# A change to a kernel

A Trainium2 kernel in raw Bass. Each change is traced through the code before it is run; then its result is given, and at the end why.

## The inputs

The reference program's inputs, by name, type and shape:

~~~text
x: float32 [6250, 256]
src: int32 [206250]
dst: int32 [206250]
edge_attr_3: float32 [206250, 3]
L0_gnn_W: float32 [256, 256]
L0_gnn_a_src: float32 [8, 32]
L0_gnn_a_dst: float32 [8, 32]
L0_gnn_edge_W: float32 [256, 3]
L0_gnn_edge_b: float32 [256]
L0_gnn_bias: float32 [256]
L0_mix_Wqkv: float32 [768, 256]
L0_mix_bqkv: float32 [768]
L0_mix_Wproj: float32 [256, 256]
L0_mix_bproj: float32 [256]
L0_mix_temperature: float32 [1, 8, 1, 1]
L0_ffn_Wr: float32 [256, 8]
L0_ffn_br: float32 [8]
L0_ffn_W1: float32 [8, 256, 256]
L0_ffn_b1: float32 [8, 256]
L0_ffn_g1: float32 [8, 256]
L0_ffn_be1: float32 [8, 256]
L0_ffn_m1: float32 [8, 256]
L0_ffn_v1: float32 [8, 256]
L0_ffn_W2: float32 [8, 256, 256]
L0_ffn_b2: float32 [8, 256]
L0_ffn_g2: float32 [8, 256]
L0_ffn_be2: float32 [8, 256]
L0_ffn_m2: float32 [8, 256]
L0_ffn_v2: float32 [8, 256]
L0_ffn_Wo: float32 [8, 256, 256]
L0_ffn_bo: float32 [8, 256]
~~~

## The kernel

This version passes the check below. Parts that the changes do not touch are left out, as marked.

~~~python
import numpy as np
import concourse.bass as bass
import concourse.mybir as mybir
from contextlib import ExitStack
F32 = mybir.dt.float32
BF16 = mybir.dt.bfloat16
I32 = mybir.dt.int32
ALU = mybir.AluOpType
ACT = mybir.ActivationFunctionType
AX = mybir.AxisListType.X
P = 128
C = 256
H = 8
HD = C // H
EXPERTS = 8
LN_EPS = 1e-5
NORM_EPS = 1e-12
BN_EPS = 1e-3
# ... lines 19 to 25 left out
VE = HD + 1
SRC_W = H * VE
# ... lines 28 to 31 left out
TG = 2
GE = TG * P
WN = P // 2
# ... lines 35 to 38 left out
def wait(eng, sem, value):
    if not (isinstance(value, int) and value <= 0):
        eng.wait_ge(sem, value)
def ready(eng, sem, k, u, inc=1):
    wait(eng, sem[u], inc * (k + 1))
def freed(eng, sem, k, u, inc=1):
    wait(eng, sem[u], inc * k)
def before(eng, sem, k, u, inc=1):
# ... lines 47 to 60 left out
def skewed(eng, n, ahead, body):
    def two(k):
        ahead(2 * k + 1, k, 1)
        body(2 * k, k, 0)
        ahead(2 * k + 2, k + 1, 0)
        body(2 * k + 1, k, 1)
    ahead(0, 0, 0)
    half = (n - 1) // 2
    turns(eng, half, two)
    if n % 2 == 0:
        ahead(n - 1, half, 1)
        body(n - 2, half, 0)
        body(n - 1, half, 1)
    else:
        body(n - 1, half, 0)
# ... lines 76 to 101 left out
def staggered(eng, n, ring, lead, ahead, body):
    def turn(k, end=ring):
        for u in range(ring):
            if u + lead < end:
                ahead(k * ring + u + lead, k + (u + lead) // ring, (u + lead) % ring)
            body(k * ring + u, k, u)
# ... lines 108 to 114 left out
class Kit:
    def __init__(self, nc, stack, tag=""):
        self.nc, self.stack, self.tag, self.sems = nc, stack, tag, []
    def sb(self, name, shape, dt=F32):
        return self.stack.enter_context(self.nc.sbuf_tensor(self.tag + name, shape, dt))
    def ps(self, name, shape, dt=F32):
        return self.stack.enter_context(self.nc.psum_tensor(self.tag + name, shape, dt))
    def sem(self, name):
        self.sems.append(self.nc.alloc_semaphore(self.tag + name))
        return self.sems[-1]
# ... lines 125 to 127 left out
    def sem2(self, name, slots=2):
        return [self.sem(f"{name}_{u}") for u in range(slots)]
def row(d, i):
    return d[bass.ds(i, 1)]
def stage_constants(nc, dims, ins, keep):
    NT, N = dims["NT"], dims["N"]
    with ExitStack() as st:
# ... lines 135 to 137 left out
        stats = s.sb("stats", [P, NT, 6])
        t0 = s.sb("t0", [P, NT])
        t1 = s.sb("t1", [P, NT])
        mean = s.sb("mean", [P, NT])
        var = s.sb("var", [P, NT])
# ... lines 143 to 145 left out
        ps_b = s.ps("ps_b", [1, C])
# ... lines 147 to 150 left out
        NX = 7
        XB = NT // NX
        x_in = [s.sem(f"x_in{b}") for b in range(NX)]
        w_in = s.sem("w_in")
# ... lines 155 to 158 left out
        stats_made = s.sem("stats_made")
        step = s.sem("step")
        var_made = s.sem("var_made")
        std_made = s.sem("std_made")
# ... lines 163 to 203 left out
                def link(ins_):
                    n[0] += 1
                    ins_.then_inc(step, 1)
                    dve.wait_ge(step, n[0])
# ... lines 208 to 240 left out
                link(nc.vector.scalar_tensor_tensor(out=keep["nmr"][:], in0=mean[:], scalar=-1.0, in1=keep["rstd"][:],
                                                    op0=ALU.mult, op1=ALU.mult))
        s.free()
def stage_heads(nc, dims, ins, keep, scr):
    NT = dims["NT"]
    R = 4
    V, A, PE = nc.vector, nc.scalar, nc.tensor
    with ExitStack() as st:
        s = Kit(nc, st, "h_")
        xn = s.sb("xn", [P, R, C])
# ... lines 251 to 254 left out
        ps_t = [s.ps(f"ps_t{u}", [P, 2, P]) for u in range(R)]
        ps_h = [s.ps(f"ps_h{u}", [P, 512]) for u in range(R)]
        xn_made = s.sem("xn_made")
# ... lines 258 to 268 left out
        with nc.Block() as block:
            @block.vector
            def _(dve):
                V.memset(keep["ones3"][:], 1.0)
                def normalise(i):
                    wait(dve, xt_done, i - R + 1)
                    V.tensor_scalar(xn[:, i % R, :], keep["x_all"][:, i, :], keep["rstd"][:, i:i + 1], keep["nmr"][:, i:i + 1],
                                    ALU.mult, ALU.add).then_inc(xn_made, 1)
# ... lines 277 to 297 left out
            def _(act):
                def put(i):
                    act.wait_ge(xt_done, i + 1)
                    A.copy(keep["xnT"][:, :, i * P:(i + 1) * P], ps_t[i % R][:]).then_inc(xnT_made, 1)
# ... lines 302 to 318 left out
            def _(pe):
                def turn(i):
                    pe.wait_ge(xn_made, i + 1)
                    wait(pe, xnT_made, i - R + 1)
                    for c in range(2):
                        last = PE.transpose(ps_t[i % R][:, c, :], xn[:, i % R, c * P:(c + 1) * P], keep["ident"][:])
                    last.then_inc(xt_done, 1)
# ... lines 326 to 354 left out
def stage_kv(nc, dims, ins, keep, scr):
    NT, N = dims["NT"], dims["N"]
    V, A, PE = nc.vector, nc.scalar, nc.tensor
    RF, TD = 4, 2 * TG
    NA = dims["NA"]
    RL, GL = HD + 1 + HD, HD + 1
    HH = H // 2
    with ExitStack() as st:
# ... lines 363 to 370 left out
        zeros = s.sb("zeros", [P, 512])
# ... lines 372 to 378 left out
        ps_g = [s.ps(f"ps_g{c}", [P, 512]) for c in range(2)]
# ... lines 380 to 382 left out
        ps_t = s.ps("ps_t", [P, 2, P])
# ... lines 384 to 409 left out
        with nc.Block() as block:
# ... lines 411 to 465 left out
            def _(pe):
# ... lines 467 to 480 left out
                def turn(i):
                    pe.wait_ge(q_made, i + 1)
                    wait(pe, qT_made, i)
                    for c in range(2):
                        last = PE.transpose(ps_t[:, c, :], qs[:, i % 2, c * P:(c + 1) * P], keep["ident"][:])
                    last.then_inc(qt_done, 1)
# ... lines 487 to 535 left out
            def _(dve):
                V.memset(kp[:, :, :, KO - 1:KO], 1.0)
                V.memset(zeros[:], 0.0).then_inc(set_up, 1)
                V.tensor_scalar(nhalf[:], keep["ident"][:], -0.5, None, ALU.mult).then_inc(half_made, 1)
# ... lines 540 to 549 left out
                def invert(i):
                    u = i % 2
                    dve.wait_ge(f_raw, i + 1)
                    V.reciprocal(fac[:, u, :], fac[:, u, :]).then_inc(fac_made, 1)
                    if i == NT - 1:
                        dve.wait_ge(fac_made, NT)
                        V.tensor_scalar(fac[:, u, :], fac[:, u, :], keep["in_range"][:, 0:1], None, ALU.mult).then_inc(masked, 1)
# ... lines 557 to 641 left out
def stage_mix(nc, dims, ins, keep, scr):
    NT, N, NP, NA = dims["NT"], dims["N"], dims["NP"], dims["NA"]
    SB = 7
    NS = NT // SB
    W = SB * P // 2
# ... lines 647 to 650 left out
    V, A, PE = nc.vector, nc.scalar, nc.tensor
    qT = keep["qT"]
    with ExitStack() as st:
# ... lines 654 to 657 left out
        pq = s.sb("pq", [P, W])
# ... lines 659 to 667 left out
        ps_n = [s.ps(f"ps_n{u}", [P, 512]) for u in range(2)]
# ... lines 669 to 699 left out
        with nc.Block() as block:
# ... lines 701 to 797 left out
            def _(dve):
                def quadratic(u):
# ... lines 800 to 813 left out
                    V.reciprocal(den[:], den[:]).then_inc(den_inv, 1)
                def invert(u):
                    dve.wait_ge(den_inv, u + 1)
                    wait(dve, rd_made, u)
                    V.tensor_copy(rows_d[:], den[:].unsqueeze(2).to_broadcast([P, M, HD])).then_inc(rows_made, 1)
                    dve.wait_ge(rows_made, u + 1)
                    wait(dve, yn_made, u - 1)
                    V.transpose(rd[:, u % 2, :], rows_d[:].rearrange("p m i -> p (m i)")).then_inc(rd_made, 1)
                def divide(u):
                    hb, c = u // 2, u % 2
                    dve.wait_ge(weighed, 4 * u + 4)
                    dve.wait_ge(rd_made, u + 1)
                    wait(dve, o_done, SB * (hb // 2 - 1))
                    V.scalar_tensor_tensor(out=ynT[:, hb // 2 % 2, c, hb % 2 * W:(hb % 2 + 1) * W], in0=ps_n[u % 2][:, 0:W], scalar=keep["v0"][:, c:c + 1],
                                           in1=rd[:, u % 2, :], op0=ALU.add, op1=ALU.mult).then_inc(yn_made, 1)
                def residual(i):
                    sb, t = i // SB, i % SB
                    dve.wait_ge(o_done, i + 1)
                    dve.wait_ge(x_in[sb % 2], 16 * (sb // 2 + 1))
                    V.tensor_tensor(xr[:, sb % 2, t, :], ps_o[:, 0:C], xr[:, sb % 2, t, :], ALU.add).then_inc(res_made, 1)
# ... lines 834 to 847 left out
    NT = -(-N // P)
# ... lines 849 to 855 left out
def lay_out(a):
    a = {n: np.asarray(v) for n, v in a.items()}
    N, E = a["x"].shape[0], a["src"].shape[0]
    d = plan_dims(N, E)
    NT, T = d["NT"], d["T"]
# ... lines 861 to 898 left out
    o["temp"] = a["L0_mix_temperature"].reshape(H)
    dst = np.full(T * GE, 1 << 20, np.int32)
    dst[:E] = a["dst"]
    src = np.zeros(T * GE, np.int32)
    src[:E] = a["src"]
    prev = np.full(T * GE, -1, np.int32)
    prev[1:] = dst[:-1]
    o["dst_rows"] = np.concatenate([prev.reshape(T, GE)[:, :1], dst.reshape(T, GE)], axis=1)
    o["group_last"] = np.ascontiguousarray(dst.reshape(T, GE)[:, GE - 1:])
    o["src_rows"] = src.reshape(T, GE)
    ea = np.zeros((T * GE, EF), np.float32)
    ea[:E] = a["edge_attr_3"]
    o["edge_f"] = np.ascontiguousarray(ea.reshape(T, GE, EF).transpose(0, 2, 1)).reshape(T, EF * GE)
    o["w_edge"] = np.concatenate([a["L0_gnn_edge_W"].T, a["L0_gnn_edge_b"][None]], axis=0)
    for n in ("W1", "W2", "Wo"):
        o[n] = np.ascontiguousarray(a["L0_ffn_" + n].reshape(EXPERTS, 2, P, C).transpose(2, 0, 1, 3))
    for n in ("b1", "g1", "be1", "m1", "v1", "b2", "g2", "be2", "m2", "v2"):
# ... lines 916 to 925 stand in the diff
    TB = -(-T // P)
    SB = 8
    SP = S // SB
    SH = S // 2
    PW = 3 * GE + 2
    FX = EF * GE
    KS = 2 * KW
    with ExitStack() as st:
# ... lines 934 to 967 left out
        f_in = s.sem2("f_in", SB)
# ... lines 969 to 974 left out
        ps_t = [s.ps(f"ps_t{u}", [P, TG, P]) for u in range(2)]
        l_in = s.sem("l_in")
        iotas = s.sem("iotas")
        step = s.sem("step")
# ... lines 979 to 995 left out
        put = s.sem("put")
        stored = s.sem("stored")
        with nc.Block() as block:
            @block.sync
            def _(sp):
# ... lines 1001 to 1004 left out
                sp.dma_start(scr["turns"][:, 0:KS].unsqueeze(0), trow_i[:].rearrange("p (w k) -> p w k", k=KS)).then_inc(stored, 16)
                sp.dma_start(scr["turns"][:, KS:2 * KS].unsqueeze(0), jrow_i[:].rearrange("p (w k) -> p w k", k=KS)).then_inc(stored, 16)
# ... lines 1007 to 1018 left out
                sp.wait_ge(put, 2 * SB)
# ... lines 1020 to 1068 left out
                        last = nc.tensor.transpose(ps_t[b % 2][:, t, 0:SP], x, keep["ident"][0:SP, 0:SP])
# ... lines 1070 to 1073 left out
                def link(ins_):
                    n[0] += 1
                    ins_.then_inc(step, 1)
                    dve.wait_ge(step, n[0])
# ... lines 1078 to 1145 left out
def backwards(v, lo, hi):
    step, n = v.ap[1]
    return bass.AP(v.tensor, v.offset + (hi - 1) * step, [v.ap[0], [-step, hi - lo]])
def stage_edges(nc, dims, ins, keep, scr):
    D, NW, NJ, T = dims["D"], dims["NW"], dims["NJ"], dims["T"]
    KS = 2 * KW
# ... lines 1152 to 1154 left out
    R = 15
    RL = 3
    RP = 2
    V, A, PE = nc.vector, nc.scalar, nc.tensor
    sums = keep["sums"]
    with ExitStack() as st:
# ... lines 1161 to 1208 left out
        ps_p, ps_g = ps_x[:, 0:GE], ps_x[:, GE + 4 * KS:GE + 4 * KS + H]
        ps_end, ps_c = ps_x[0:H, GE:GE + 2 * KS], ps_x[:, GE + 2 * KS:GE + 4 * KS]
        c_in = s.sem("c_in")
        w_in = s.sem("w_in")
# ... lines 1213 to 1253 left out
        shifted = s.sem("shifted")
# ... lines 1255 to 1271 left out
        with nc.Block() as block:
# ... lines 1273 to 1470 left out
            def _(dve):
# ... lines 1472 to 1512 left out
                def back(w):
                    dve.wait_ge(run_made, w + 1)
                    V.tensor_tensor_scan(backwards(seg[:], 0, GE), backwards(pen_w[:, w % 2, :], 1, GE + 1), backwards(run_f[:], 0, GE), NEG, ALU.add, ALU.max).then_inc(seg_made, 1)
# ... lines 1516 to 1520 left out
                def chain_runs(w):
# ... lines 1522 to 1525 left out
                    V.tensor_tensor_scan(runs[:, u, 1:2 * KS + 1], chain_w[:, u, 0, :], ps_end, runs[:, u, 0:1], ALU.add, ALU.max).then_inc(chained, 1)
                def carry_on(w):
                    u = w % 2
                    dve.wait_ge(chained, w + 1)
                    V.tensor_tensor(carry[:], runs[:, u, 0:2 * KS], chain_w[:, u, 1, :], ALU.add).then_inc(carry_made, 1)
                    V.tensor_copy(runs[:, 1 - u, 0:1], runs[:, u, KS:KS + 1]).then_inc(kept, 1)
                def fall(w):
                    dve.wait_ge(carry_made, w + 1)
                    V.tensor_scalar(gap[:], carry[:, 0:1], runs[:, w % 2, 2 * KS:2 * KS + 1], 0.0, ALU.subtract, ALU.min).then_inc(gap_made, 1)
# ... lines 1535 to 1537 left out
                def pick_sum(w):
                    dve.wait_ge(picked_made, w + 1)
                    V.reduce_sum(cfb[:], picked[:], AX).then_inc(cfb_made, 1)
                def lead(w):
                    dve.wait_ge(cfb_made, w + 1)
                    V.scalar_tensor_tensor(out=seg[:], in0=pen_w[:, w % 2, GE + 1:2 * GE + 1], scalar=cfb[:, 0:1], in1=seg[:], op0=ALU.add, op1=ALU.max).then_inc(led_made, 1)
                def shift(w):
                    dve.wait_ge(led_made, w + 1)
                    V.scalar_tensor_tensor(out=seg[:], in0=pen_w[:, w % 2, 2 * GE + 1:3 * GE + 1], scalar=cfb[:, 1:2], in1=seg[:], op0=ALU.add, op1=ALU.max).then_inc(tops_made, 1)
                    dve.wait_ge(tops_made, w + 1)
                    V.tensor_tensor(sc[:], sc[:], seg[:], ALU.subtract).then_inc(shifted, 1)
                def rescale(w, j):
                    dve.wait_ge(a_made, w + 1)
                    V.tensor_scalar(fac[:], ps_g, first[:, w % 2, 0:1], first[:, w % 2, 1:2], ALU.mult, ALU.add).then_inc(fac_made, 1)
# ... lines 1552 to 1554 left out
                    V.tensor_tensor(y, y, fac[:].unsqueeze(2).to_broadcast([P, H, VE]), ALU.mult).then_inc(scaled, 1)
                def add(d, sub):
# ... lines 1557 to 1565 left out
                    V.tensor_tensor(y, ps_a[:, sub, 0:SRC_W], y, ALU.add).then_inc(added, 1)
                def weigh(d):
# ... lines 1568 to 1570 left out
                    V.tensor_tensor(v, v, a_w[:, w % 2, k].unsqueeze(3).to_broadcast([P, TD, H, HD]), ALU.mult).then_inc(weighed, 1)
                spreader(0)
                NZ = -(-NJ // LAG)
                for tau in range(D + LAG + 1):
# ... lines 1575 to 1579 left out
                    if tau < LAG:
                        V.memset(sums[:, tau * NZ:min(NJ, (tau + 1) * NZ), :], 0.0).then_inc(cleared, 1)
# ... lines 1582 to 1602 left out
                    elif chain == 1:
                        fall(w - 1)
                    elif chain == 2:
                        lead(w - 1)
                    if tau >= LAG + 1:
                        add(tau - LAG - 1, 1)
                    if chain == 0:
                        both_ends(w - 1)
                    elif chain == 2:
                        shift(w - 1)
                    elif chain == 3:
                        weigh(tau - LAG)
        s.free()
def stage_combine(nc, dims, ins, keep, scr):
# ... lines 1617 to 1691 stand in the diff
                def link(ins_):
                    n[0] += 1
                    ins_.then_inc(step, 1)
                    dve.wait_ge(step, n[0])
                def invert(i):
                    u = i % R
                    dve.wait_ge(banded[u], i // R + 1)
                    V.tensor_scalar(den[:, i % 2], ps_n[u][:, 0:SRC_W].rearrange("p (h e) -> p h e", e=VE)[:, :, 0], DEN_MIN, None, ALU.max).then_inc(den_made, 1)
                def divide(i):
                    u = i % R
                    dve.wait_ge(den_made, i + 1)
                    V.reciprocal(inv[:, i % 2], den[:, i % 2]).then_inc(inv_made, 1)
# ... lines 1704 to 1819 stand in the diff
    SB = 7
    NS = NT // SB
    W = SB * P // 2
# ... lines 1823 to 1856 stand in the diff
                turns(sp, NS, body)
# ... lines 1858 to 1898 stand in the diff
                        for q in range(4):
                            m, hf = q // 2, q % 2
                            act.wait_ge(l1_done[q], turn + 1)
                            wait(act, l2_done[3], turn)
                            nc.scalar.activation(h1[:, m, hf * W:(hf + 1) * W], ps[q][:, 0:W], ACT.Relu,
                                                 scale=scale["1"][:, e, m:m + 1], bias=shift["1"][:, e, m:m + 1]).then_inc(h1_made[q], 1)
                        for q in range(4):
                            m, hf = q // 2, q % 2
                            act.wait_ge(l2_done[q], turn + 1)
                            wait(act, o_done[3], turn)
                            nc.scalar.activation(h2[:, m, hf * W:(hf + 1) * W], ps[q][:, 0:W], ACT.Relu,
                                                 scale=scale["2"][:, e, m:m + 1], bias=shift["2"][:, e, m:m + 1]).then_inc(h2_made[q], 1)
                turns(act, NS, body)
            @block.tensor
            def _(pe):
# ... lines 1914 to 1920 stand in the diff
                            for c in range(2):
                                last = nc.tensor.matmul(ps[q][:, 0:W], w["W1"][:, e, c, m * P:(m + 1) * P],
                                                        keep["xT"][:, c, bass.ds(i * 2 * W + hf * W, W)],
                                                        start=(c == 0), stop=(c == 1))
                            last.then_inc(l1_done[q], 1)
                        for q in range(4):
                            m, hf = q // 2, q % 2
                            pe.wait_ge(h1_made[hf], turn + 1)
                            pe.wait_ge(h1_made[2 + hf], turn + 1)
                            pe.wait_ge(h1_made[q], turn + 1)
                            for c in range(2):
                                last = nc.tensor.matmul(ps[q][:, 0:W], w["W2"][:, e, c, m * P:(m + 1) * P],
                                                        h1[:, c, hf * W:(hf + 1) * W], start=(c == 0), stop=(c == 1))
                            last.then_inc(l2_done[q], 1)
                        for b in range(SB):
                            q, r = b // 2, b % 2
                            if b in (0, SB // 2):
                                for m in range(2):
                                    pe.wait_ge(h2_made[2 * m + (b > 0)], turn + 1)
                            if r == 0:
                                wait(pe, o_added[q], turn * (2 if q < 3 else 1))
                            for c in range(2):
                                last = nc.tensor.matmul(ps_o[q][:, r, :], h2[:, c, b * P:(b + 1) * P], w["Wo"][:, e, c, :],
                                                        start=(c == 0), stop=(c == 1))
# ... lines 1945 to 1948 left out
def build(nc, dims, ins, out):
    NT, S = dims["NT"], dims["S"]
    def dram(name, shape, dt=F32):
        return nc.dram_tensor("scratch_" + name, shape, dt, kind="Internal").ap()
    NJ, NW, KS = dims["NJ"], dims["NW"], 2 * KW
    scr = dict(
        src_rows=dram("src_rows", (NT, P, SRC_W)), dst_parts=dram("dst_parts", (NJ, 2, WN, HALF), BF16),
        x_mix=dram("x_mix", (NT, P, C)),
# ... lines 1957 to 1962 left out
    with ExitStack() as whole:
        kit = Kit(nc, whole, "k_")
        keep = dict(ident=kit.sb("ident", [P, P]), iota_row=kit.sb("iota_row", [P, P]), iota_p=kit.sb("iota_p", [P, 1]))
        with ExitStack() as part:
            kit = Kit(nc, part, "kn_")
            keep.update(
                x_all=kit.sb("x_all", [P, NT, C]), w_proj=kit.sb("w_proj", [P, 2, C]), ones3=kit.sb("ones3", [3, P], BF16),
                b_rows=kit.sb("b_rows", [3, 3 * C], BF16), gq=kit.sb("gq", [P, 2, 4, P]), own_blk=kit.sb("own_blk", [P, 2, P]), lin_blk=kit.sb("lin_blk", [P, 2, P]),
                den_blk=kit.sb("den_blk", [P, 2, P]), ls=kit.sb("ls", [P, 2]), v0=kit.sb("v0", [P, 2]))
            keep["qT"] = keep["x_all"][:].rearrange("p t c -> p (t c)").rearrange("p (c n) -> p c n", c=2)
            with ExitStack() as nodes:
                kit = Kit(nc, nodes, "kq_")
                keep.update(
                    w_h=kit.sb("w_h", [P, 2, SRC_W]), w_qkv=kit.sb("w_qkv", [P, 2, 3 * C]), b_parts=kit.sb("b_parts", [1, 3, 3 * C], BF16),
                    c_out=kit.sb("c_out", [P, 2 * H]), in_range=kit.sb("in_range", [P, 1]),
                    rstd=kit.sb("rstd", [P, NT]), nmr=kit.sb("nmr", [P, NT]))
                stage_constants(nc, dims, ins, keep)
                stage_plan(nc, dims, ins, keep, scr)
                keep["xnT"] = kit.sb("xnT", [P, 2, NT * P])
                stage_heads(nc, dims, ins, keep, scr)
                stage_kv(nc, dims, ins, keep, scr)
            stage_mix(nc, dims, ins, keep, scr)
        with ExitStack() as part:
            kit = Kit(nc, part, "ke_")
            keep["sums"] = kit.sb("sums", [P, NJ, SRC_W])
# ... lines 1988 to 1997 stand in the diff
    import numpy as np
    import concourse.bacc as bacc
    from concourse.bass_utils import run_bass_kernel_spmd
    arrays, dims = lay_out(inputs)
    nc = bacc.Bacc("TRN2", target_bir_lowering=False, num_devices=1)
    ins = {n: nc.dram_tensor("in_" + n, a.shape, mybir.dt.from_np(a.dtype), kind="ExternalInput").ap() for n, a in arrays.items()}
    out = nc.dram_tensor("out_rows", (dims["NT"] * P, C), F32, kind="ExternalOutput").ap()
    build(nc, dims, ins, out.rearrange("(t p) c -> p t c", p=P))
    r = run_bass_kernel_spmd(nc, [{"in_" + n: np.ascontiguousarray(a) for n, a in arrays.items()}], core_ids=[0])
    return r.results[0]["out_rows"][:dims["N"]]
~~~

## The check

Each version is built for the chip and then run in the instruction-level simulator with its race detector on. The run must end, and the outputs must be finite and agree with the reference within bounds. A version can fail by a data race, a semaphore race, a deadlock, NaN or inf, wrong values, a read of memory that it has not written, or a refusal by the build. The simulator fills memory that was never written with NaN and refuses most reads of bytes that still belong to an earlier tile.

## Change 1, to the kernel above

~~~diff
--- before.py
+++ after.py
@@ -916,10 +916,7 @@
         o[n] = cols(a["L0_ffn_" + n])
     o["Wr"] = halves(a["L0_ffn_Wr"])
     o["br"] = a["L0_ffn_br"]
-    bo = np.zeros((P // EXPERTS, EXPERTS, P // EXPERTS, C), np.float32)
-    for b in range(P // EXPERTS):
-        bo[b, :, b, :] = a["L0_ffn_bo"]
-    o["bo_blocks"] = bo.reshape(P, P // EXPERTS, C)
+    o["bo"] = a["L0_ffn_bo"]
     return o, d
 def stage_plan(nc, dims, ins, keep, scr):
     T, S, NJ, NW = dims["T"], dims["S"], dims["NJ"], dims["NW"]
@@ -1617,75 +1614,78 @@
     NT = dims["NT"]
     SB = 7
     NG = NT // SB
-    BB = P // EXPERTS
-    NB = -(-NT // BB)
     R = 3
-    V = nc.vector
-    sums = keep["sums"]
-    x1, gate = keep["y_all"], keep["gate"]
+    LATE = 2 * SB + R
+    V, A, PE = nc.vector, nc.scalar, nc.tensor
+    sums, norm = keep["sums"], keep["norm"]
+    x1, gate, xT = keep["y_all"], keep["gate"], keep["xT"]
     with ExitStack() as st:
         s = Kit(nc, st, "b_")
         band_sum = s.sb("band_sum", [P, WN])
         wr = s.sb("wr", [P, 2, EXPERTS])
         br = s.sb("br", [P, EXPERTS])
-        bo = s.sb("bo", [P, BB, C])
-        xm = s.sb("xm", [P, 2, SB, C])
+        agg = s.sb("agg", [P, 2, C])
         den = s.sb("den", [P, 2, H])
         inv = s.sb("inv", [P, 2, H])
         stats = s.sb("stats", [P, NT, 6])
-        t0 = s.sb("t0", [P, NT])
-        t1 = s.sb("t1", [P, NT])
-        mean = s.sb("mean", [P, NT])
+        total = s.sb("total", [P, NT])
+        apart = s.sb("apart", [P, NT])
+        var = s.sb("var", [P, NT])
         rstd = s.sb("rstd", [P, NT])
         nmr = s.sb("nmr", [P, NT])
-        xn = s.sb("xn", [P, 2, C])
-        xT = s.sb("xT", [P, 2, 2, P])
-        lg = s.sb("lg", [P, NT, EXPERTS])
-        gateT = s.sb("gateT", [P, NB, P])
+        top = s.sb("top", [P, NT])
+        lg = agg[:].rearrange("p u c -> p (u c)")[:, 0:NT * EXPERTS].rearrange("p (t e) -> p t e", e=EXPERTS)
         ps_n = [s.ps(f"ps_n{u}", [P, 512]) for u in range(R)]
         ps_t = [s.ps(f"ps_t{u}", [P, 2, P]) for u in range(2)]
-        ps_g = s.ps("ps_g", [P, NB, P])
-        ps_b = [s.ps(f"ps_b{u}", [P, 2, C]) for u in range(2)]
-        ps_l = [ps_n[u][:, 0:EXPERTS] for u in range(2)]
+        ps_l = s.ps("ps_l", [P, NT, EXPERTS])
         w_in = s.sem("w_in")
         band_in = s.sem("band_in")
-        xm_in = s.sem2("xm_in")
+        norm_in = s.sem("norm_in")
+        experts_in = s.sem("experts_in")
+        xm_in = [s.sem(f"xm_in{g}") for g in range(NG)]
         banded = s.sem2("banded", R)
         den_made = s.sem("den_made")
         inv_made = s.sem("inv_made")
         divided = s.sem2("divided", R)
-        div_made = s.sem("div_made")
         x1_made = s.sem("x1_made")
-        step = s.sem("step")
         stats_made = s.sem("stats_made")
+        total_made = s.sem("total_made")
+        apart_made = s.sem("apart_made")
+        within_made = s.sem("within_made")
+        between_made = s.sem("between_made")
         var_made = s.sem("var_made")
         std_made = s.sem("std_made")
+        rstd_made = s.sem("rstd_made")
         norm_made = s.sem("norm_made")
-        xn_made = s.sem2("xn_made")
-        turned_x = s.sem2("turned_x")
-        xT_made = s.sem2("xT_made")
-        xT_kept = s.sem2("xT_kept")
-        logits_done = s.sem2("logits_done")
-        lg_made = s.sem2("lg_made")
+        xn_made = s.sem("xn_made")
+        turned_x = s.sem("turned_x")
+        xT_made = s.sem("xT_made")
+        logits_done = s.sem("logits_done")
+        step = s.sem("step")
         shifted = s.sem("shifted")
         exps = s.sem("exps")
-        gate_made = s.sem("gate_made")
-        gate_turned = s.sem("gate_turned")
-        gateT_made = s.sem("gateT_made")
-        bias_done = s.sem2("bias_done")
-        bias_added = s.sem2("bias_added")
-        NP = -(-NT // 2)
+        veps_made = s.sem("veps_made")
+        vstd_made = s.sem("vstd_made")
+        def batch(g):
+            return slice(SB * g, SB * (g + 1))
         with nc.Block() as block:
             @block.sync
             def _(sp):
                 sp.dma_start(band_sum[:], ins["band_sum"]).then_inc(band_in, 16)
                 for g in range(NG):
-                    wait(sp, x1_made, SB * (g - 1))
-                    sp.dma_start(xm[:, g % 2], scr["x_mix"][g * SB:(g + 1) * SB].rearrange("g p w -> p g w")).then_inc(xm_in[g % 2], 16)
-                    if g == 0:
+                    sp.dma_start(x1[:, batch(g), :], scr["x_mix"][batch(g)].rearrange("g p w -> p g w")).then_inc(xm_in[g], 16)
+                    if g == 1:
                         sp.dma_start(wr[:], ins["Wr"]).then_inc(w_in, 16)
                         sp.dma_start(br[:], ins["br"].partition_broadcast(P)).then_inc(w_in, 16)
-                        sp.dma_start(bo[:], ins["bo_blocks"]).then_inc(w_in, 16)
+                        for n in ("b1", "g1", "be1", "m1", "v1", "b2", "g2", "be2", "m2", "v2"):
+                            sp.dma_start(norm[n][:], ins[n]).then_inc(norm_in, 16)
+                for u in range(R):
+                    sp.wait_ge(banded[u], len(range(u, NT, R)))
+                for e in range(EXPERTS):
+                    for m, n in enumerate(("W1", "W2", "Wo")):
+                        sp.dma_start(keep["weights"][:, m, e], ins[n][:, e]).then_inc(experts_in, 16)
+                sp.dma_start(keep["bo"].rearrange("p e c -> p (e c)"), ins["bo"].rearrange("e c -> (e c)").partition_broadcast(P)).then_inc(experts_in, 16)
+                sp.wait_ge(experts_in, 16 * (3 * EXPERTS + 1))
             @block.vector
             def _(dve):
                 n = [0]
@@ -1704,116 +1704,144 @@
                     if i > 0:
                         residual(i - 1)
                     dve.wait_ge(inv_made, i + 1)
-                    V.tensor_tensor(x1[:, i, :].rearrange("p (h d) -> p h d", d=HD),
+                    wait(dve, x1_made, i - 1)
+                    V.tensor_tensor(agg[:, i % 2, :].rearrange("p (h d) -> p h d", d=HD),
                                     ps_n[u][:, 0:SRC_W].rearrange("p (h e) -> p h e", e=VE)[:, :, 1:VE],
                                     inv[:, i % 2].unsqueeze(2).to_broadcast([P, H, HD]), ALU.mult).then_inc(divided[u], 1)
                 def residual(i):
                     g = i // SB
                     if i % SB == 0:
-                        dve.wait_ge(xm_in[g % 2], 16 * (g // 2 + 1))
+                        dve.wait_ge(xm_in[g], 16)
                     dve.wait_ge(divided[i % R], i // R + 1)
-                    V.tensor_tensor(x1[:, i, :], x1[:, i, :], xm[:, g % 2, i % SB, :], ALU.add).then_inc(x1_made, 1)
+                    V.tensor_tensor(x1[:, i, :], agg[:, i % 2, :], x1[:, i, :], ALU.add).then_inc(x1_made, 1)
                 def measure(i):
                     dve.wait_ge(x1_made, i + 1)
                     V.bn_stats(stats[:, i, :], x1[:, i, :]).then_inc(stats_made, 1)
-                for i in range(NT):
-                    invert(i)
-                    if i > 1:
+                def add_means(g):
+                    b = batch(g)
+                    dve.wait_ge(stats_made, SB * (g + 1))
+                    V.tensor_tensor(apart[:, b], stats[:, b, 1], stats[:, b, 4], ALU.subtract).then_inc(apart_made, 1)
+                    V.tensor_tensor(total[:, b], stats[:, b, 1], stats[:, b, 4], ALU.add).then_inc(total_made, 1)
+                def within(g):
+                    b = batch(g)
+                    V.scalar_tensor_tensor(out=var[:, b], in0=stats[:, b, 2], scalar=C * LN_EPS, in1=stats[:, b, 5], op0=ALU.add, op1=ALU.add).then_inc(within_made, 1)
+                def between(g):
+                    b = batch(g)
+                    dve.wait_ge(apart_made, g + 1)
+                    V.scalar_tensor_tensor(out=apart[:, b], in0=apart[:, b], scalar=0.25, in1=apart[:, b], op0=ALU.mult, op1=ALU.mult).then_inc(between_made, 1)
+                def variance(g):
+                    b = batch(g)
+                    dve.wait_ge(within_made, g + 1)
+                    dve.wait_ge(between_made, g + 1)
+                    V.scalar_tensor_tensor(out=var[:, b], in0=var[:, b], scalar=1.0 / C, in1=apart[:, b], op0=ALU.mult, op1=ALU.add).then_inc(var_made, 1)
+                def inverse(g):
+                    b = batch(g)
+                    dve.wait_ge(std_made, g + 1)
+                    V.reciprocal(rstd[:, b], var[:, b]).then_inc(rstd_made, 1)
+                def offset(g):
+                    b = batch(g)
+                    dve.wait_ge(rstd_made, g + 1)
+                    dve.wait_ge(total_made, g + 1)
+                    V.scalar_tensor_tensor(out=nmr[:, b], in0=total[:, b], scalar=-0.5, in1=rstd[:, b], op0=ALU.mult, op1=ALU.mult).then_inc(norm_made, 1)
+                for i in range(NT + 2):
+                    if i < NT:
+                        invert(i)
+                    j, g = (i - 2) % SB, (i - 2) // SB - 1
+                    if i >= 2:
                         measure(i - 2)
-                    divide(i)
-                residual(NT - 1)
-                measure(NT - 2)
-                measure(NT - 1)
-                dve.wait_ge(stats_made, NT)
-                link(V.tensor_tensor(t0[:], stats[:, :, 1], stats[:, :, 4], ALU.add))
-                link(V.tensor_scalar(mean[:], t0[:], 0.5, None, ALU.mult))
-                link(V.tensor_tensor(t0[:], stats[:, :, 1], stats[:, :, 4], ALU.subtract))
-                link(V.tensor_tensor(t0[:], t0[:], t0[:], ALU.mult))
-                link(V.tensor_scalar(t0[:], t0[:], 0.25, LN_EPS, ALU.mult, ALU.add))
-                link(V.tensor_tensor(t1[:], stats[:, :, 2], stats[:, :, 5], ALU.add))
-                V.scalar_tensor_tensor(out=t1[:], in0=t1[:], scalar=1.0 / C, in1=t0[:], op0=ALU.mult, op1=ALU.add).then_inc(var_made, 1)
-                dve.wait_ge(std_made, 1)
-                link(V.reciprocal(rstd[:], t1[:]))
-                V.scalar_tensor_tensor(out=nmr[:], in0=mean[:], scalar=-1.0, in1=rstd[:], op0=ALU.mult, op1=ALU.mult).then_inc(norm_made, 1)
-                dve.wait_ge(w_in, 48)
-                def keep_turned(i, k, u):
-                    ready(dve, xT_made, k, u)
-                    V.tensor_copy(keep["xT"][:, :, bass.ds(i * P, P)], xT[:, u]).then_inc(xT_kept[u], 1)
-                def logits(i, k, u):
-                    ready(dve, logits_done, k, u)
-                    V.tensor_tensor(lg[:, bass.ds(i, 1), :], ps_l[u].unsqueeze(1), br[:].unsqueeze(1), ALU.add).then_inc(lg_made[u], 1)
-                skewed(dve, NT, keep_turned, logits)
-                ready(dve, lg_made, NT // 2, 0)
-                link(V.reduce_max(t0[:], lg[:], AX))
-                V.tensor_tensor(lg[:], lg[:], t0[:].unsqueeze(2).to_broadcast([P, NT, EXPERTS]), ALU.subtract).then_inc(shifted, 1)
+                    if g >= 0:
+                        if j == 0:
+                            add_means(g)
+                        elif j == 1:
+                            within(g)
+                        elif j == 2:
+                            variance(g)
+                        elif j == 4:
+                            inverse(g)
+                    if i < NT:
+                        divide(i)
+                    elif i == NT:
+                        residual(NT - 1)
+                    if g >= 0:
+                        if j == 1:
+                            between(g)
+                        elif j == 5:
+                            offset(g)
+                g = NG - 1
+                add_means(g)
+                within(g)
+                between(g)
+                variance(g)
+                inverse(g)
+                offset(g)
+                dve.wait_ge(norm_in, 160)
+                for q in "12":
+                    V.tensor_scalar(norm["v" + q][:], norm["v" + q][:], BN_EPS, None, ALU.add).then_inc(veps_made, 1)
+                for q in "12":
+                    link(V.tensor_tensor(norm["b" + q][:], norm["b" + q][:], norm["m" + q][:], ALU.subtract))
+                for m, q in enumerate("12"):
+                    dve.wait_ge(vstd_made, m + 1)
+                    link(V.reciprocal(norm["v" + q][:], norm["v" + q][:]))
+                    link(V.tensor_tensor(norm["g" + q][:], norm["g" + q][:], norm["v" + q][:], ALU.mult))
+                    link(V.tensor_tensor(norm["b" + q][:], norm["b" + q][:], norm["g" + q][:], ALU.mult))
+                    link(V.tensor_tensor(norm["b" + q][:], norm["b" + q][:], norm["be" + q][:], ALU.add))
+                dve.wait_ge(w_in, 32)
+                dve.wait_ge(logits_done, NT)
+                dve.wait_ge(x1_made, NT)
+                link(V.tensor_tensor(lg, ps_l[:], br[:].unsqueeze(1).to_broadcast([P, NT, EXPERTS]), ALU.add))
+                link(V.reduce_max(top[:], lg, AX))
+                V.tensor_tensor(lg, lg, top[:].unsqueeze(2).to_broadcast([P, NT, EXPERTS]), ALU.subtract).then_inc(shifted, 1)
                 dve.wait_ge(exps, 1)
-                link(V.reduce_sum(t0[:], lg[:], AX))
-                link(V.reciprocal(t0[:], t0[:]))
-                V.tensor_tensor(gate[:], lg[:], t0[:].unsqueeze(2).to_broadcast([P, NT, EXPERTS]), ALU.mult).then_inc(gate_made, 1)
-                for n_ in range(NP):
-                    k, u = n_ // 2, n_ % 2
-                    b = min(2, NT - 2 * n_)
-                    ready(dve, bias_done, k, u)
-                    v = x1[:, 2 * n_:2 * n_ + b, :]
-                    V.tensor_tensor(v, ps_b[u][:, 0:b, :], v, ALU.add).then_inc(bias_added[u], 1)
+                link(V.reduce_sum(top[:], lg, AX))
+                link(V.reciprocal(top[:], top[:]))
+                link(V.tensor_tensor(gate[:], lg, top[:].unsqueeze(2).to_broadcast([P, NT, EXPERTS]), ALU.mult))
             @block.scalar
             def _(act):
-                act.wait_ge(var_made, 1)
-                nc.scalar.activation(t1[:], t1[:], ACT.Sqrt).then_inc(std_made, 1)
-                act.wait_ge(norm_made, 1)
-                def normalise(i, k, u):
-                    freed(act, turned_x, k, u)
-                    nc.scalar.activation(xn[:, u, :], x1[:, bass.ds(i, 1), :].rearrange("p o c -> p (o c)"), ACT.Identity,
-                                         scale=rstd[:, bass.ds(i, 1)], bias=nmr[:, bass.ds(i, 1)]).then_inc(xn_made[u], 1)
-                def put(i, k, u):
-                    ready(act, turned_x, k, u)
-                    freed(act, logits_done, k, u)
-                    freed(act, xT_kept, k, u)
-                    nc.scalar.copy(xT[:, u], ps_t[u][:]).then_inc(xT_made[u], 1)
-                skewed(act, NT, normalise, put)
+                def normalise(i):
+                    A.activation(xT[:, :, i * P:(i + 1) * P], x1[:, i, :].rearrange("p (c n) -> p c n", c=2), ACT.Identity, scale=rstd[:, i:i + 1], bias=nmr[:, i:i + 1]).then_inc(xn_made, 1)
+                def put(i):
+                    act.wait_ge(turned_x, i + 1)
+                    A.copy(xT[:, :, i * P:(i + 1) * P], ps_t[i % 2][:]).then_inc(xT_made, 1)
+                for g in range(NG):
+                    act.wait_ge(var_made, g + 1)
+                    A.activation(var[:, batch(g)], var[:, batch(g)], ACT.Sqrt).then_inc(std_made, 1)
+                    act.wait_ge(norm_made, g + 1)
+                    normalise(SB * g)
+                    for i in range(SB * g, SB * (g + 1)):
+                        if i + 1 < SB * (g + 1):
+                            normalise(i + 1)
+                        put(i)
+                for m, q in enumerate("12"):
+                    act.wait_ge(veps_made, m + 1)
+                    A.activation(norm["v" + q][:], norm["v" + q][:], ACT.Sqrt).then_inc(vstd_made, 1)
                 act.wait_ge(shifted, 1)
-                nc.scalar.activation(lg[:], lg[:], ACT.Exp).then_inc(exps, 1)
-                act.wait_ge(gate_turned, 1)
-                for b in range(NB):
-                    m = min(P, NT * EXPERTS - b * P)
-                    nc.scalar.copy(gateT[0:m, b, :], ps_g[0:m, b, :]).then_inc(gateT_made, 1)
+                A.activation(lg, lg, ACT.Exp).then_inc(exps, 1)
             @block.tensor
             def _(pe):
+                def turn(i):
+                    pe.wait_ge(xn_made, i + 1)
+                    wait(pe, xT_made, i - 1)
+                    for c in range(2):
+                        last = PE.transpose(ps_t[i % 2][:, c, :], xT[:, c, i * P:(i + 1) * P], keep["ident"][:])
+                    last.then_inc(turned_x, 1)
+                def logits(i):
+                    pe.wait_ge(xT_made, i + 1)
+                    for c in range(2):
+                        last = PE.matmul(ps_l[:, i, :], xT[:, c, i * P:(i + 1) * P], wr[:, c, :], start=(c == 0), stop=(c == 1))
+                    last.then_inc(logits_done, 1)
                 pe.wait_ge(band_in, 16)
-                for i in range(NT):
-                    u = i % R
-                    wait(pe, divided[u], i // R)
-                    for b in range(2):
-                        last = nc.tensor.matmul(ps_n[u][b * WN:(b + 1) * WN, 0:SRC_W], band_sum[:], sums[:, 2 * i + b, :], start=True, stop=True)
-                    last.then_inc(banded[u], 1)
-                pe.wait_ge(w_in, 48)
-                def turn(i, k, u):
-                    ready(pe, xn_made, k, u)
-                    freed(pe, xT_made, k, u)
-                    for c in range(2):
-                        last = nc.tensor.transpose(ps_t[u][:, c, :], xn[:, u, c * P:(c + 1) * P], keep["ident"][:])
-                    last.then_inc(turned_x[u], 1)
-                def logits(i, k, u):
-                    ready(pe, xT_made, k, u)
-                    freed(pe, lg_made, k, u)
-                    for c in range(2):
-                        last = nc.tensor.matmul(ps_l[u], xT[:, u, c, :], wr[:, c, :], start=(c == 0), stop=(c == 1))
-                    last.then_inc(logits_done[u], 1)
-                skewed(pe, NT, turn, logits)
-                pe.wait_ge(gate_made, 1)
-                flat = gate[:].rearrange("p j e -> p (j e)")
-                for b in range(NB):
-                    m = min(P, NT * EXPERTS - b * P)
-                    last = nc.tensor.transpose(ps_g[0:m, b, :], flat[:, b * P:b * P + m], keep["ident"][:])
-                last.then_inc(gate_turned, 1)
-                pe.wait_ge(gateT_made, NB)
-                for n in range(NP):
-                    k, u = n // 2, n % 2
-                    freed(pe, bias_added, k, u)
-                    for i in range(2 * n, min(NT, 2 * n + 2)):
-                        m = min(P, NT * EXPERTS - i // BB * P)
-                        last = nc.tensor.matmul(ps_b[u][:, i % 2, :], gateT[0:m, i // BB, :], bo[0:m, i % BB, :], start=True, stop=True)
-                    last.then_inc(bias_done[u], 1)
+                pe.wait_ge(w_in, 32)
+                for i in range(NT + LATE + 2):
+                    if i < NT:
+                        u = i % R
+                        wait(pe, divided[u], i // R)
+                        for b in range(2):
+                            last = PE.matmul(ps_n[u][b * WN:(b + 1) * WN, 0:SRC_W], band_sum[:], sums[:, 2 * i + b, :], start=True, stop=True)
+                        last.then_inc(banded[u], 1)
+                    if 0 <= i - LATE < NT:
+                        turn(i - LATE)
+                    if 0 <= i - LATE - 1 < NT:
+                        logits(i - LATE - 1)
         s.free()
 def stage_experts(nc, dims, ins, keep, scr, out):
     NT = dims["NT"]
@@ -1823,34 +1851,21 @@
     with ExitStack() as st:
         s = Kit(nc, st, "e_")
         w = {n: keep["weights"][:, m] for m, n in enumerate(("W1", "W2", "Wo"))}
-        norm = {n: s.sb(n, [P, EXPERTS, 2]) for n in ("b1", "g1", "be1", "m1", "v1", "b2", "g2", "be2", "m2", "v2")}
-        scale = {n: s.sb(f"scale{n}", [P, EXPERTS, 2]) for n in "12"}
-        shift = {n: s.sb(f"shift{n}", [P, EXPERTS, 2]) for n in "12"}
-        h1 = s.sb("h1", [P, 2, 2 * W])
-        h2 = s.sb("h2", [P, 2, 2 * W])
+        scale, shift = {n: keep["norm"]["g" + n] for n in "12"}, {n: keep["norm"]["b" + n] for n in "12"}
+        h1, h2 = (keep["spare"][:, m * 4 * W:(m + 1) * 4 * W].rearrange("p (c n) -> p c n", c=2) for m in range(2))
         ps = [s.ps(f"ps{b}", [P, 512]) for b in range(4)]
         ps_o = [s.ps(f"ps_o{b}", [P, 2, C]) for b in range(4)]
-        norm_in = s.sem("norm_in")
-        w_in = [s.sem(f"w_in{e}") for e in range(EXPERTS)]
-        step = s.sem("step")
-        veps_made = s.sem("veps_made")
-        std_made = s.sem("std_made")
-        norm_made = s.sem("norm_made")
         l1_done = [s.sem(f"l1_done{q}") for q in range(4)]
         h1_made = [s.sem(f"h1_made{q}") for q in range(4)]
         l2_done = [s.sem(f"l2_done{q}") for q in range(4)]
         h2_made = [s.sem(f"h2_made{q}") for q in range(4)]
         o_done = [s.sem(f"o_done{b}") for b in range(4)]
+        b_added = [s.sem(f"b_added{b}") for b in range(4)]
         o_added = [s.sem(f"o_added{b}") for b in range(4)]
         out_stored = s.sem("out_stored")
         with nc.Block() as block:
             @block.sync
             def _(sp):
-                for n in norm:
-                    sp.dma_start(norm[n][:], ins[n]).then_inc(norm_in, 16)
-                for e in range(EXPERTS):
-                    for n in w:
-                        sp.dma_start(w[n][:, e], ins[n][:, e]).then_inc(w_in[e], 16)
                 def body(i):
                     sp.wait_ge(o_added[3], EXPERTS * (i + 1))
                     sp.dma_start(out[:, bass.ds(i * SB, SB), :], keep["y_all"][:, bass.ds(i * SB, SB), :]).then_inc(out_stored, 16)
@@ -1858,41 +1873,27 @@
                 sp.wait_ge(out_stored, 16 * NS)
             @block.vector
             def _(dve):
-                n = [0]
-                def link(ins_):
-                    n[0] += 1
-                    ins_.then_inc(step, 1)
-                    dve.wait_ge(step, n[0])
-                dve.wait_ge(norm_in, 160)
                 V = nc.vector
-                for q in "12":
-                    V.tensor_scalar(norm["v" + q][:], norm["v" + q][:], BN_EPS, None, ALU.add).then_inc(veps_made, 1)
-                for m, q in enumerate("12"):
-                    dve.wait_ge(std_made, m + 1)
-                    link(V.reciprocal(norm["v" + q][:], norm["v" + q][:]))
-                    link(V.tensor_tensor(scale[q][:], norm["g" + q][:], norm["v" + q][:], ALU.mult))
-                    link(V.tensor_tensor(shift[q][:], norm["b" + q][:], norm["m" + q][:], ALU.subtract))
-                    link(V.tensor_tensor(shift[q][:], shift[q][:], scale[q][:], ALU.mult))
-                    V.tensor_tensor(shift[q][:], shift[q][:], norm["be" + q][:], ALU.add).then_inc(norm_made, 1)
                 def body(i):
                     for e in range(EXPERTS):
                         turn = i * EXPERTS + e
                         for b in range(SB):
+                            q = b // 2
+                            wait(dve, o_added[q], turn * (2 if q < 3 else 1))
+                            y = keep["y_all"][:, bass.ds(i * SB + b, 1), :].rearrange("p o c -> p (o c)")
+                            V.scalar_tensor_tensor(out=y, in0=keep["bo"][:, e, :], scalar=keep["gate"][:, bass.ds(i * SB + b, 1), e:e + 1].rearrange("p o e -> p (o e)"),
+                                                   in1=y, op0=ALU.mult, op1=ALU.add).then_inc(b_added[q], 1)
+                        for b in range(SB):
                             q, r = b // 2, b % 2
                             if r == 0:
                                 dve.wait_ge(o_done[q], turn + 1)
-                            pq = 2 if q < 3 else 1
-                            wait(dve, o_added[q], turn * pq)
+                            dve.wait_ge(b_added[q], (turn + 1) * (2 if q < 3 else 1))
                             y = keep["y_all"][:, bass.ds(i * SB + b, 1), :].rearrange("p o c -> p (o c)")
                             V.scalar_tensor_tensor(out=y, in0=ps_o[q][:, r, :], scalar=keep["gate"][:, bass.ds(i * SB + b, 1), e:e + 1].rearrange("p o e -> p (o e)"),
                                                    in1=y, op0=ALU.mult, op1=ALU.add).then_inc(o_added[q], 1)
                 turns(dve, NS, body)
             @block.scalar
             def _(act):
-                for m, q in enumerate("12"):
-                    act.wait_ge(veps_made, m + 1)
-                    nc.scalar.activation(norm["v" + q][:], norm["v" + q][:], ACT.Sqrt).then_inc(std_made, 1)
-                act.wait_ge(norm_made, 2)
                 def body(i):
                     for e in range(EXPERTS):
                         turn = i * EXPERTS + e
@@ -1914,7 +1915,6 @@
                 def body(i):
                     for e in range(EXPERTS):
                         turn = i * EXPERTS + e
-                        pe.wait_ge(w_in[e], 48)
                         for q in range(4):
                             m, hf = q // 2, q % 2
                             wait(pe, h2_made[q], turn)
@@ -1988,10 +1988,12 @@
             stage_edges(nc, dims, ins, keep, scr)
             kit = Kit(nc, part, "kx_")
             flat = keep["sums"][:].rearrange("p j w -> p (j w)")
-            NX, NE = 2 * NT * P, 3 * EXPERTS * 2 * C
+            NE, NB = 3 * EXPERTS * 2 * C, EXPERTS * C
             keep.update(y_all=kit.sb("y_all", [P, NT, C]), gate=kit.sb("gate", [P, NT, EXPERTS]),
-                        xT=flat[:, 0:NX].rearrange("p (c n) -> p c n", c=2),
-                        weights=flat[:, NX:NX + NE].rearrange("p (m e c n) -> p m e c n", m=3, e=EXPERTS, c=2))
+                        xT=kit.sb("xT", [P, 2, NT * P]), norm={n + q: kit.sb(n + q, [P, EXPERTS, 2]) for q in "12" for n in ("b", "g", "be", "m", "v")},
+                        weights=flat[:, 0:NE].rearrange("p (m e c n) -> p m e c n", m=3, e=EXPERTS, c=2),
+                        bo=flat[:, NE:NE + NB].rearrange("p (e c) -> p e c", e=EXPERTS),
+                        spare=flat[:, NE + NB:])
             stage_combine(nc, dims, ins, keep, scr)
             stage_experts(nc, dims, ins, keep, scr, out)
 def kernel(**inputs):
~~~

### Trace

1. The diff, in order.
- `lay_out`: `bo_blocks` becomes a plain `bo`.
- `stage_combine` buffers: `xm`, `xn`, the small `xT`, `gateT`, the old `bo`, `ps_g` and `ps_b` go. `agg` [P,2,C], the statistics vectors and `ps_l` [P,NT,8] arrive, and `lg` is a view of `agg`.
- Sync queue: `x_mix` goes straight into `x1`, with the norm parameters issued in the same loop at `g == 1`, then the weights and `bo` into `sums` once the `banded` waits are met.
- Vector queue: statistics are computed per group of 7 tiles inside the divide loop. BN folding moves here.
- Scalar queue: per group Sqrt, `normalise` and `put`, with the full-width `xT` used in place.
- Tensor queue: band matmuls, `turn` and `logits` are interleaved with `LATE = 2 * SB + R` = 17.
- `stage_experts`: weight loads and BN folding are removed, and bias is added through `b_added`.
- `build`: `xT` and `norm` get their own SBUF, while `weights`, `bo` and `spare` are views of `sums`.

2. Extents. `NE` = 3·8·2·256 = 12288 and `NB` = 2048, so `spare` starts at 14336. `h1` and `h2` take 2·4·448 = 3584, ending at 17920. The old layout needed 256·NT + 12288 elements inside `sums`. If NJ = 2·NT, that means 528·NT ≥ 256·NT + 12288, so NT ≥ 46, and with groups of seven NT ≥ 49. Then `sums` holds at least 25872 elements and 17920 fits. `lg` needs 8·NT ≤ 512, and `ps_l` needs 32·NT ≤ 2048 bytes; both hold for 49. The definition of NT and NJ is left out.

3. Space at NT = 49, NJ = 98. `sums` 103488, `y_all` 50176, `xT` 50176, `gate` 1568, norm 640, ident and iotas about 1056: 207104 bytes. The combine stage adds `band_sum` 256, `wr` 64, `br` 32, `agg` 2048, `den` and `inv` 128, `stats` 1176 and six vectors of 196, 1176: 4880. The total is 211984, plus under 200 for rounding to 32 bytes, against about 208 KiB. Tight, but it fits on these dimensions. Banks: 3 + 2 + 1 = 6.

4. Can `agg` be overwritten early? The write for tile i waits `x1_made` ≥ i-1, which is `residual(i - 2)`, the last reader of slot i%2. `residual(i)` waits on `divided[i % R]` ≥ i//R + 1 and on `xm_in[g]`. Each `xm_in[g]` has exactly one DMA, so 16 means fully landed.

5. Can the in-place `xT` race? `normalise(i)` writes tile i's columns. `turn(i)` waits `xn_made` ≥ i+1 and `put(i)` waits `turned_x` ≥ i+1, so the write-back follows both transposes. `logits(i)` waits `xT_made` ≥ i+1. `turn(i)` waits `xT_made` ≥ i-1, which is `put(i - 2)`, freeing `ps_t[i % 2]`. The data edges are closed.

6. Accumulation in `ps_l`: each tile's `start` clears the bits of the bank, but the previous tile's two matmuls have already been issued and, by the Trainium skill's PSUM page, matmul writes land in issue order. Only one group is open at a time and the data stays.

7. Statistics by hand. For i ≥ 9, g = (i-2)//7 - 1 and j = (i-2)%7. Group 0: `add_means` at i=9, `within` and `between` at 10, `variance` at 11, `inverse` at 13, `offset` at 14. Group 1: 16, 17, 18, 20, 21. `add_means(0)` needs `stats_made` 7; `measure(6)` was issued at i=8. These waits are satisfied.

8. Does the interleave make progress in group 0? `inverse(0)` at i=13 needs `std_made` 1. The scalar engine has nothing before Sqrt(0), so it follows `variance(0)`. `offset(0)` is issued in iteration 14. PE reaches `turn(0)` at its trip 17, after band matmul 17, which waits `divided[2]` ≥ 5: tiles 2, 5, 8, 11, 14, so `divide(14)`. That comes before `offset(0)` without depending on it. The first group starts.

9. Same question for group 1. On the vector queue at i=20, j=4 and g=1, the code issues `invert(20)`, `measure(18)`, then `inverse(1)`, and only afterwards `divide(i)`. `inverse(1)` begins `dve.wait_ge(std_made, g + 1)`, that is 2.

10. Who gives the second `std_made`? The scalar queue's trip g=1: `act.wait_ge(var_made, 2)`, then Sqrt. `variance(1)` was issued at i=18, so that wait can be met. But this trip stands behind the whole inner loop of g=0, whose last call is `put(6)`, with `act.wait_ge(turned_x, 7)`. The seventh `turned_x` comes from `turn(6)`.

11. When does PE issue `turn(6)`? `turn(i - LATE)` with i - 17 = 6 gives trip 23. At its head trip 23 runs `wait(pe, divided[u], i // R)`: u = 23%3 = 2, value 23//3 = 7. Increments of `divided[2]` come from tiles 2, 5, 8, 11, 14, 17, 20; the seventh is tile 20. So PE cannot pass before the divide of tile 20.

12. Is tile 20's divide before or after `inverse(1)`? The vector body reads `elif j == 4: inverse(g)` and then `if i < NT: divide(i)`. The divide stands after the wait. The vector queue is strict FIFO by the Trainium skill's TensorE page, so nothing can go around it.

13. The cycle: vector at `std_made` ≥ 2 needs scalar Sqrt(1); scalar at `turned_x` ≥ 7 needs PE `turn(6)`; PE at `divided[2]` ≥ 7 needs vector `divide(20)`, queued behind the first wait. Check that PE could not have turned tile 6 earlier: trip 22 does `turn(5)` and `logits(4)`, so `turned_x` is 6. `divided[2]` stands at 6, from tile 17. No other increments of these three semaphores exist in the stage. NT ≥ 21 is enough for this, far below step 2's figure.

14. Remaining places. The `banded[u]` waits on sync have the right totals before `sums` is overwritten, and `experts_in` counts 25 DMAs. BN folding links its steps and waits `vstd_made`. In the experts stage `b_added` reaches (turn+1)·2, or ·1 for q=3, matching the pairs. `o_added` orders each bias write behind the previous expert. No earlier fault appears there, and the run never gets there.

15. Weighing. The three-engine cycle at tile 20 depends on no timing and is reached on every schedule. Before it, the printed accesses are ordered, and the space sum fits with under 1 KiB left, a smaller risk. The forecast is a deadlock in the combine stage, with the vector engine waiting for the second `std_made`.

Verdict before the run: it deadlocks (chance of passing: 3 in 100).

### Result

The version deadlocked.

~~~text
DeadlockException: Deadlock detected!
simulate(): machine quiescent with 28 timeline(s) still parked — deadlock:
  core 0 I-76492: parked on SemWait { wait: SyncWait { sync_type: semaphore, id: 111, ant_name: Some("b_banded_0"), wait_mode: sem_ge_imm, wait_value: Some(17), wait_reg: None }, receive_overhead_ns: 0 }
  core 0 I-76764: parked on SemWait { wait: SyncWait { sync_type: semaphore, id: 126, ant_name: Some("b_std_made"), wait_mode: sem_ge_imm, wait_value: Some(2), wait_reg: None }, receive_overhead_ns: 7 }
  core 0 I-77228: parked on SemWait { wait: SyncWait { sync_type: semaphore, id: 130, ant_name: Some("b_turned_x"), wait_mode: sem_ge_imm, wait_value: Some(7), wait_reg: None }, receive_overhead_ns: 8 }
[cut]
~~~

## Trying a fix

Steps 9 to 13 found this fault. The parked waits on `b_std_made` for 2 and `b_turned_x` for 7 are its vector and scalar sides; the list is cut before PE's line. `b_banded_0` for 17 is the sync queue. `turn(6)` must come one trip earlier.

~~~diff
--- before.py
+++ after.py
@@ -1616,5 +1616,5 @@
     NG = NT // SB
     R = 3
-    LATE = 2 * SB + R
+    LATE = 2 * SB + R - 1
     V, A, PE = nc.vector, nc.scalar, nc.tensor
     sums, norm = keep["sums"], keep["norm"]
~~~

With `LATE` 16, `turn(7g-1)` stands at trip 7g+15, whose band matmul needs only `divide(7g+12)`, queued before `inverse(g)`. `turn(7g)` stands at trip 7g+16, after the band matmul of tile 7g+14 that `offset(g)` depends on, so no new cycle appears. The loop bound still covers the last `logits`. Space is unchanged. The remaining risk is a hidden fault in the group tails or in the expert stage, which never ran. Chance of passing: 88 in 100.

The patched version passed the check.

The run confirms that with `LATE` 16 the combine stage gets past the wait and the check is met; the patched version was not run on a chip. The patch cures the fault, giving up one trip of the band matmuls' lead over `turn`. 16 is the largest value that avoids this cycle. "must come one trip earlier" is too strong: calling `inverse(g)` after `divide(i)` would also uncross the order (not run).

## Why change 1 failed

The rule is that each engine takes its own waits and instructions in program order. It comes from the code's order plus the Trainium skill's TensorE page: ScalarE and VectorE queues are strict FIFO, and matmuls stay in program order. Before the change all divides stood ahead of the single Sqrt wait, and all band matmuls ahead of the first `turn`, so no divide stood behind a wait for `std_made`. A chip would hang too (not run).

The trace in hindsight. Steps 9 to 13 decided it. Step 13 is false in one place: "NT ≥ 21 is enough for this". Trip 23's wait stands under `if i < NT`, so the cycle as traced needs NT ≥ 24, or 28 in whole groups of seven. The wait for 17 in `b_banded_0` settles the count: `len(range(0, NT, 3))` = 17 with groups of seven gives NT = 49, the figure steps 2 and 3 worked with. NJ = 2·NT remains an assumption about left-out lines. The patched version passed, so space was no obstacle, and step 14 was right to find no further fault in the places it names.

To carry over. When per-group work is interleaved across in-order queues, take each wait placed ahead of a producer in the same loop body and follow it through every queue's program order, past the first group, checking whether it leads back to that producer.
